# A change to a kernel

A Trainium2 kernel in raw Bass. Each change is traced through the code before it is run; then its result is given, and at the end why.

## The inputs

From the reference program:

~~~python
kernel_name = 'mk_vit_tower_cls_d2_tok_img1024_r4_d69e80'
~~~

The reference program's inputs, by name, type and shape:

~~~text
x: float32 [8, 512, 256, 4]
cls_tok: float32 [1, 1, 256]
L0_tok_weight: float32 [256, 4]
L0_tok_weighted_sum: float32 [256, 256]
L0_attn_sf_w: float32 [256, 256]
L0_attn_sf_b: float32 [256]
L0_attn_mask: float32 [256, 256]
L0_attn_wq: float32 [256, 256]
L0_attn_bq: float32 [256]
L0_attn_wk: float32 [256, 256]
L0_attn_bk: float32 [256]
L0_attn_wv: float32 [256, 256]
L0_attn_bv: float32 [256]
L0_attn_wo: float32 [256, 256]
L0_attn_bo: float32 [256]
L0_attn_ff1_w: float32 [1024, 256]
L0_attn_ff1_b: float32 [1024]
L0_attn_ff2_w: float32 [256, 1024]
L0_attn_ff2_b: float32 [256]
L0_attn_g1: float32 [256]
L0_attn_b1: float32 [256]
L0_attn_g2: float32 [256]
L0_attn_b2: float32 [256]
L0_attn_g3: float32 [256]
L0_attn_b3: float32 [256]
L0_ffn_w_gate: float32 [704, 256]
L0_ffn_w_up: float32 [704, 256]
L0_ffn_w_down: float32 [256, 704]
L1_attn_w_in: float32 [1024, 256]
L1_attn_b_in: float32 [1024]
L1_attn_w_conv: float32 [512, 1, 4]
L1_attn_b_conv: float32 [512]
L1_attn_w_xproj: float32 [32, 512]
L1_attn_w_dt: float32 [16, 512]
L1_attn_b_dt: float32 [16]
L1_attn_w_out: float32 [256, 512]
L1_ffn_W_qkv: float32 [256, 768]
L1_ffn_b_qkv: float32 [768]
L1_ffn_W_gate: float32 [256, 8]
L1_ffn_b_gate: float32 [8]
L1_ffn_W_experts: float32 [8, 256, 256]
L1_ffn_b_experts: float32 [8, 256]
~~~

## The kernel

This version passes the check below. Parts that the changes do not touch are left out, as marked.

~~~python
import concourse.bass as bass
from concourse import mybir
from contextlib import ExitStack
import numpy as np
FP32 = mybir.dt.float32
BF16 = mybir.dt.bfloat16
U32 = mybir.dt.uint32
ALU = mybir.AluOpType
ACT = mybir.ActivationFunctionType
AX = mybir.AxisListType.X
P = 128
B, S, D, DP1 = 8, 512, 256, 4
KD = D // P
NH, HD = 16, 16
# ... lines 15 to 19 left out
TB = S // P
# ... lines 21 to 39 left out
def past(eng, sem, value):
    if not isinstance(value, int) or value > 0:
        eng.wait_ge(sem, value)
class Chain:
    def __init__(self, eng, sem, base=0):
        self.eng, self.sem, self.base, self.n = eng, sem, base, 0
    def did(self, ins):
        ins.then_inc(self.sem, 1)
        self.n += 1
    def wait(self):
        self.eng.wait_ge(self.sem, self.base + self.n)
    def link(self, ins):
        self.did(ins)
        self.wait()
class Area:
# ... lines 55 to 57 left out
    def sb(self, name, shape, dt=FP32):
        return self.ctx.enter_context(self.nc.sbuf_tensor(f"{self.name}_{name}", shape, dt))
# ... lines 60 to 73 left out
class Ahead:
    def __init__(self, region, sem):
        self.region, self.sem, self.at, self.loads = region, sem, 0, []
    def take(self, *shape):
        n = int(np.prod(shape))
        view = self.region[:, self.at:self.at + n]
        self.at += n
        if len(shape) == 1:
            return view
        names = "abc"[:len(shape)]
        sizes = {m: shape[i] for i, m in enumerate(names)}
        return view.rearrange(f"p ({' '.join(names)}) -> p {' '.join(names)}", **sizes)
# ... lines 86 to 106 left out
def pass_constants(nc, env, io):
    a = Area(nc, "const")
    with a.ctx:
        s_in = a.sem("in")
        s_zero = a.sem("zero")
        block = a.block()
        @block.sync
        def _(sp):
            sp.dma_start(env.ident[:, :], io["ident"]).then_inc(s_in, 16)
            sp.dma_start(env.cols[:, :], io["cols"]).then_inc(s_in, 16)
            sp.wait_ge(s_zero, 1)
            sp.dma_start(env.h[0:B, 0, :], io["cls_tok"][0].to_broadcast([B, D])).then_inc(s_in, 16)
# ... lines 119 to 121 left out
        def _(dve):
            nc.vector.memset(env.h[:, 0, :], 0.0).then_inc(s_zero, 1)
# ... lines 124 to 126 left out
def pass_tokens(nc, env, io):
    a = Area(nc, "tok")
    KT = DP1 * KD
    ps = env.ps
    with a.ctx:
# ... lines 132 to 153 left out
        def _(sp):
            load_weight(sp, wsT[:, :, :], io["wsT"], s_w)
            sp.dma_start(wd[:, :, :], io["wdT"].rearrange("d o -> (d o)").rearrange("(a n) -> a n", a=1)
                         .to_broadcast([P, DP1 * D]).rearrange("p (d o) -> p d o", d=DP1)).then_inc(s_w, 16)
# ... lines 158 to 161 left out
            for s, u, n in tiles(sp):
                if known(s) == 0:
                    continue
                for half, used in enumerate((s_tok0, s_tok)):
                    if known(s) >= 3:
                        sp.wait_ge(used, s - 2)
                    ks = slice(half * KT // 2, (half + 1) * KT // 2)
                    sp.dma_start(xin[:, u, ks, :], io["xk"][s - 1, :, ks, :]).then_inc(s_xin[2 * half + u], 16)
# ... lines 170 to 228 left out
        def _(pool):
            pool.wait_ge(s_bc, 1)
            for s, u, n in tiles(pool):
# ... lines 232 to 240 left out
                ch.link(nc.gpsimd.tensor_tensor(t1[:, 3:4], t1[:, 2:3], env.eps[:, :], ALU.add))
# ... lines 242 to 245 left out
        def _(dve):
# ... lines 247 to 251 left out
            for k in range(KD):
                last = nc.vector.tensor_copy(b_rep[:, k, :], col(env, "b1", k).to_broadcast([P, P]))
# ... lines 254 to 261 left out
            for s, u, n in tiles(dve, 5):
                ch = Chain(dve, c_dve, s)
                if known(s) >= 1:
                    dve.wait_ge(s_h, s)
                ch.link(nc.vector.bn_stats(st[:, :], env.h[:, s, :]))
# ... lines 267 to 272 left out
                nc.vector.tensor_scalar(x0[:, u, :], env.h[:, s, :], mv[:, u, 0:1], rs[:, u, 0:1],
                                        ALU.subtract, ALU.mult).then_inc(s_x0, 1)
# ... lines 275 to 280 left out
class Norm:
# ... lines 282 to 304 left out
    def apply(self, dve, src, s, u, s_T):
# ... lines 306 to 308 left out
        self.nc.vector.tensor_scalar(self.z[:, u, :], src, self.mv[:, u, 0:1], self.rs[:, u:u + 1],
                                     ALU.subtract, ALU.mult).then_inc(self.s_z, 1)
QK_W = 4 * P
def pass_qkv(nc, env, io):
    a = Area(nc, "qkv")
    ps = env.ps
    with a.ctx:
# ... lines 316 to 322 left out
        rest = a.sb("rest", [P, 2, QK_W])
        parts = a.sb("parts", [P, 2, 3, QK_W], BF16)
        ln = Norm(nc, env, a)
        s_rep, s_pb, s_bias, s_fold, s_kbd = (a.sem(n) for n in ("rep", "pb", "bias", "fold", "kbd"))
        s_T, s_zT, s_qk, s_v, s_qkf, s_p0, s_rest, s_p1, s_p2, s_va, s_c, s_cls = (
            a.sem(n) for n in ("T", "zT", "qk", "v", "qkf", "p0", "rest", "p1", "p2", "va", "c", "cls"))
        s_out, s_vout, s_cout = a.sems("out", 2), a.sems("vout", 2), a.sems("cout", 2)
        s_took = a.sem("took")
# ... lines 331 to 334 left out
        def _(sp):
            def class_out(s, u):
                sp.wait_ge(s_cls, s)
                sp.sem_inc(s_took, 1)
                sp.dma_start(io["cls_w"][:, s - 1, :], cls_s[:, u, :]).then_inc(s_cout[u], 16)
            for s, u, n in tiles(sp, 5):
                sp.wait_ge(s_p2, s + 1)
                sp.dma_start(io["qk_parts"][:, :, :, s, :].rearrange("c m p t -> p (c m) t"),
                             parts[:, u, :, :].rearrange("p c (m t) -> p (c m) t", t=P)).then_inc(s_out[u], 16)
# ... lines 344 to 347 left out
            sp.wait_ge(s_out[0], 16 * ((NT + 1) // 2))
            sp.wait_ge(s_out[1], 16 * (NT // 2))
# ... lines 350 to 354 left out
        def _(pe):
# ... lines 356 to 389 left out
            def class_scores(s, u):
                pe.wait_ge(s_kbd, 1)
                pe.wait_ge(s_qkf, s + 1)
                if known(s) >= 3:
                    pe.wait_ge(s_cls, s - 2)
# ... lines 395 to 408 left out
        def _(act):
# ... lines 410 to 418 left out
            def take_qk(s, u, n):
# ... lines 420 to 431 left out
                if known(s) >= 2:
                    act.wait_ge(s_p2, s - 1)
                    act.wait_ge(s_out[u], 16 * n)
                nc.scalar.copy(parts[:, u, 0, :], qkf[:, u, :]).then_inc(s_p0, 1)
            def take_class(s, u, n):
# ... lines 437 to 439 left out
                nc.scalar.activation(cls_s[:, u, :], ps[0:NH, 6 + u, 0:P], ACT.Relu).then_inc(s_cls, 1)
# ... lines 441 to 450 left out
        def _(pool):
            def third(s, u):
                pool.wait_ge(s_p1, s + 1)
                nc.gpsimd.tensor_tensor(parts[:, u, 2, :], rest[:, u, :], parts[:, u, 1, :], ALU.subtract)\
# ... lines 455 to 462 left out
        def _(dve):
            for k in range(KD):
                last = nc.vector.tensor_copy(b_rep[:, k, :], col(env, "b2", k).to_broadcast([P, P]))
# ... lines 466 to 479 left out
            def split(s, u):
                dve.wait_ge(s_p0, s + 1)
                past(dve, s_p2, s - 1)
                nc.vector.tensor_tensor(rest[:, u, :], qkf[:, u, :], parts[:, u, 0, :], ALU.subtract).then_inc(s_rest, 1)
                dve.wait_ge(s_rest, s + 1)
                nc.vector.tensor_copy(parts[:, u, 1, :], rest[:, u, :]).then_inc(s_p1, 1)
# ... lines 486 to 510 left out
HG = 4
NG = NH // HG
HALF = NH // 2
PQ = (0, 0, 0, 1, 1, 2)
PK = (0, 1, 2, 0, 1, 0)
def load_half(sp, io, b, half, qs, ks, v, cls_w, sem):
    heads = slice(half * HALF, (half + 1) * HALF)
    for c in range(len(PQ)):
        for m, dst, part in ((half, qs, PQ[c]), (2 + half, ks, PK[c])):
# ... lines 520 to 525 left out
def pass_causal(nc, env, io):
    a = Area(nc, "causal")
    ps = env.ps
    R = HD * len(PQ)
    with a.ctx:
        qs = a.sb("qs", [R, 2, HALF, S], BF16)
        ks = a.sb("ks", [R, 2, HALF, S], BF16)
# ... lines 533 to 541 left out
        w = env.early[0][:, 0:HG * 2 * S].rearrange("p (j u t) -> p j u t", j=HG, u=2)
        ctx = a.sb("ctx", [P, 2, S])
        den = a.sb("den", [P, 2, TB, HG])
        s_w, s_z0, s_prod, s_c8, s_vps, s_vbd = (a.sem(n) for n in ("w", "z0", "prod", "c8", "vps", "vbd"))
        s_load = a.sems("load", 2)
        s_sc, s_relu, s_p = (a.sems(n, HG) for n in ("sc", "relu", "p"))
        s_pv, s_ctxs, s_t, s_o, c_dve = (a.sem(n) for n in ("pv", "ctxs", "t", "o", "c_dve"))
        block = a.block()
        STEPS = NG * TB
        @block.sync
        def _(sp):
# ... lines 553 to 556 left out
            for half in range(2):
                load_half(sp, io, 0, half, qs[:, half], ks[:, half], v[:, half], cls_w[:, half, :], s_load[half])
            env.ahead["mlp"].start(sp)
            with sp.Fori(1, B) as b:
                for half in range(2):
                    sp.wait_ge(s_pv, STEPS * (b - 1) + STEPS // 2 * (half + 1))
                    load_half(sp, io, b, half, qs[:, half], ks[:, half], v[:, half], cls_w[:, half, :], s_load[half])
        @block.tensor
        def _(pe):
# ... lines 566 to 573 left out
            def scores(b, g, kt):
                q = STEPS * b + TB * g + kt
                half, hh = g // 2, HG * (g % 2)
                if kt == 0 and g % 2 == 0:
                    pe.wait_ge(s_load[half], 16 * LOADS * (b + 1))
                for j in range(HG):
                    past(pe, s_p[j] if j % 2 else s_relu[j], q)
                    nc.tensor.matmul(ps[:, j, kt * P:S], ks[:, half, hh + j, kt * P:(kt + 1) * P],
                                     qs[:, half, hh + j, kt * P:S], start=True, stop=True).then_inc(s_sc[j], 1)
            def class_value(b, g):
                past(pe, s_ctxs, NG * b + g - 1)
                nc.tensor.matmul(ps[:, 4 + g % 2, :], vbd[:, HG * g:HG * (g + 1), :].rearrange("h a d -> h (a d)"),
                                 cls_w[:, g // 2, :], start=True, stop=False, skip_group_check=True)
            def values(b, g, kt):
                q = STEPS * b + TB * g + kt
                half, hh = g // 2, HG * (g % 2)
                bank = 4 + g % 2
                for j in range(HG):
                    pe.wait_ge(s_p[j], q + 1)
                    last = nc.tensor.matmul(ps[2 * HD * j:2 * HD * j + HD + 1, bank, kt * P:S],
                                            v[:, half, kt, (hh + j) * (HD + 1):(hh + j + 1) * (HD + 1)],
                                            w[:, j, kt % 2, 0:S - kt * P], start=False, stop=(kt == TB - 1),
                                            skip_group_check=True, tile_position=(0, 2 * HD * j))
                last.then_inc(s_pv, 1)
            def turn(b, g):
                n = NG * b + g
                pe.wait_ge(s_ctxs, n + 1)
                past(pe, s_o, n)
# ... lines 602 to 604 left out
                last.then_inc(s_t, 1)
            def batch(b, first=False):
                for g in range(NG):
                    for kt in range(TB):
# ... lines 609 to 614 left out
                        if g or kt:
                            values(b, g if kt else g - 1, kt - 1 if kt else TB - 1)
                        elif not first:
                            values(b - 1, NG - 1, TB - 1)
# ... lines 619 to 623 left out
            values(B - 1, NG - 1, TB - 1)
            turn(B - 1, NG - 1)
        @block.scalar
        def _(act):
            def weigh(b, g, kt):
                q = STEPS * b + TB * g + kt
                for j in (0, 2):
                    act.wait_ge(s_sc[j], q + 1)
                    past(act, s_pv, q - 1)
                    nc.scalar.activation(w[:, j, kt % 2, 0:S - kt * P], ps[:, j, kt * P:S], ACT.Relu).then_inc(s_relu[j], 1)
            def take(b, g):
                n = NG * b + g
                act.wait_ge(s_pv, TB * (n + 1))
                past(act, s_t, n - 1)
                nc.scalar.copy(ctx[:, g % 2, :], ps[:, 4 + g % 2, :]).then_inc(s_ctxs, 1)
            def batch(b, first=False):
                for g in range(NG):
                    for kt in range(TB):
                        weigh(b, g, kt)
                        if kt == 0:
                            if g:
                                take(b, g - 1)
                            elif not first:
                                take(b - 1, NG - 1)
# ... lines 648 to 650 left out
            take(B - 1, NG - 1)
        @block.gpsimd
        def _(pool):
            with pool.Fori(0, B) as b:
                for g in range(NG):
                    for kt in range(TB):
                        for j in (0, 2):
                            pool.wait_ge(s_relu[j], STEPS * b + TB * g + kt + 1)
                            nc.gpsimd.tensor_tensor(w[:, j, kt % 2, 0:P], w[:, j, kt % 2, 0:P], causal[:, 0:P],
                                                    ALU.mult).then_inc(s_p[j], 1)
        @block.vector
        def _(dve):
            ch = Chain(dve, c_dve)
            nc.vector.memset(vbd[:, :, :], 0.0)
            nc.vector.memset(env.o[:, 0, :], 0.0)
            ch.link(nc.vector.tensor_tensor(prod[:, :, :], env.qk0[:, 0:2, :], env.qk0[:, 2:4, :], ALU.mult))
            dve.sem_inc(s_prod, 1)
            dve.wait_ge(s_c8, 1)
            ch.link(nc.vector.tensor_scalar(c8[:, 0, :], ps[0:B, 6, 0:NH], 0.0, None, ALU.max))
            ch.link(nc.vector.tensor_scalar(c8[:, 1, :], c8[:, 0, :], 1e-9, None, ALU.add))
            ch.link(nc.vector.reciprocal(c8[:, 2, :], c8[:, 1, :]))
            ch.link(nc.vector.tensor_tensor(c8[:, 3, :], c8[:, 0, :], c8[:, 2, :], ALU.mult))
            dve.wait_ge(s_w, 64)
            nc.vector.tensor_tensor(env.o[0:B, 0, :].rearrange("p (h d) -> p h d", d=HD),
                                    v0[0:B, :].rearrange("p (h d) -> p h d", d=HD + 1)[:, :, 0:HD],
                                    c8[:, 3, :].rearrange("p (h a) -> p h a", a=1).to_broadcast([B, NH, HD]), ALU.mult)
# ... lines 677 to 680 left out
            def weigh(b, g, kt):
                q = STEPS * b + TB * g + kt
                for j in (1, 3):
                    dve.wait_ge(s_sc[j], q + 1)
                    past(dve, s_pv, q - 1)
                    nc.vector.scalar_tensor_tensor(w[:, j, kt % 2, 0:S - kt * P], ps[:, j, kt * P:S], 0.0,
                                                   causal[:, 0:S - kt * P], ALU.max, ALU.mult).then_inc(s_p[j], 1)
            def divide(b, g):
                n = NG * b + g
                dve.wait_ge(s_t, n + 1)
                sums = ps[:, 6, :].rearrange("p (t j d) -> p t j d", j=HG, d=2 * HD)
                ch = Chain(dve, c_dve, 5 + 2 * n)
                ch.link(nc.vector.tensor_scalar(den[:, 0, :, :], sums[:, :, :, HD:HD + 1].rearrange("p t j d -> p t (j d)"),
                                                1e-9, None, ALU.add))
                ch.link(nc.vector.reciprocal(den[:, 1, :, :], den[:, 0, :, :]))
                for t in range(TB):
                    o = env.o[:, 1 + TB * b + t, HG * HD * g:HG * HD * (g + 1)].rearrange("p (j d) -> p j d", d=HD)
                    last = nc.vector.tensor_tensor(o, sums[:, t, :, 0:HD],
                                                   den[:, 1, t, :].rearrange("p (j a) -> p j a", a=1)
                                                   .to_broadcast([P, HG, HD]), ALU.mult)
                last.then_inc(s_o, 1)
# ... lines 702 to 717 left out
class Quantizer:
    def __init__(self, ch, x, val, spacing, small):
# ... lines 720 to 722 left out
        self.ch, self.val, self.spacing = ch, val, spacing
        self.x_blocks, self.val_blocks = blocks(x), blocks(val)
        self.top, self.sc, self.ri, self.r1 = (small[:, i, 0:nb] for i in range(4))
        self.each = [v.rearrange("p (n a) -> p n a", a=1).to_broadcast([P, nb, BLK]) for v in (self.ri, self.sc)]
def round_blocks(nc, rows, done):
    for q in rows:
        q.ch.did(nc.vector.tensor_reduce(q.top, q.x_blocks, AX, ALU.max, apply_absolute_value=True))
# ... lines 730 to 750 left out
    for q, sem in zip(rows, done):
        q.ch.wait()
        nc.vector.tensor_tensor(q.val, q.val, q.spacing, ALU.subtract).then_inc(sem, 1)
RLINKS = 8
def pass_mlp(nc, env, io):
    a = Area(nc, "mlp")
    ps = env.ps
    KF = FF // P
    T_O, T_Z, X2, FA, FB, F2 = range(6)
    with a.ctx:
# ... lines 761 to 874 left out
        def _(dve):
# ... lines 876 to 893 left out
            def round_weights(n):
# ... lines 895 to 897 left out
                q = Quantizer(Chain(dve, c_w, RLINKS * n), piece, wv[:, :], wsp[:, :], w_small)
# ... lines 899 to 917 left out
def pass_fp4(nc, env, io):
    a = Area(nc, "fp4")
    ps = env.ps
    GW = I4 // 2
    T_Z, G0, U0, T_H, DN = 0, 1, 3, 5, 7
    with a.ctx:
# ... lines 924 to 1033 left out
        def _(pool):
# ... lines 1035 to 1040 left out
            def scale(s, u, rounded, val, small, free, out, done):
# ... lines 1042 to 1044 left out
                nc.gpsimd.tensor_tensor(blocks(out), blocks(val[:, u, :]),
                                        small[:, u, 1, :].rearrange("p (n a) -> p n a", a=1).to_broadcast([P, nb, BLK]),
# ... lines 1047 to 1065 left out
        def _(dve):
            nc.vector.memset(hq[:, I4:IP], 0.0)
            def row_z(s, u):
                dve.wait_ge(ln.s_z, s + 1)
                past(dve, s_zq, s - 1)
                return Quantizer(Chain(dve, c_z, RLINKS * s), ln.z[:, u, :], zv[:, u, :], zsp[:, u, :], z_small[:, u])
            def row_h(s, u):
                dve.wait_ge(s_hh, s + 1)
                past(dve, s_hq, s - 1)
                return Quantizer(Chain(dve, c_h, RLINKS * s), hh[:, u, :], hv[:, u, :], hsp[:, u, :], h_small[:, u])
# ... lines 1076 to 1096 left out
def pass_ssm_in(nc, env, io):
    a = Area(nc, "ssm")
    ps = env.ps
    X0, Z16, T0, PR = 0, 4, 5, 7
    H = DC - 1
    with a.ctx:
# ... lines 1103 to 1259 left out
        def _(dve):
# ... lines 1261 to 1271 left out
            def convolve(b):
                n = b + 1
                w = width(b)
                for m in range(MI):
                    ch = Chain(dve, c_dve, 4 + (DC - 1) * (MI * (n - 1) + m)) if w == S else None
# ... lines 1277 to 1282 left out
                    ch.link(nc.vector.tensor_scalar(cv[:, m, :], xb[:, m, 0:S], wc[0], None, ALU.mult))
                    for j in range(1, DC):
                        ins = nc.vector.scalar_tensor_tensor(cv[:, m, :], xb[:, m, j:j + S], wc[j], cv[:, m, :],
                                                             ALU.mult, ALU.add)
                        if j < DC - 1:
                            ch.link(ins)
# ... lines 1289 to 1293 left out
            ch = Chain(dve, c_dve)
# ... lines 1295 to 1297 left out
            dve.sem_inc(s_xb0, 1)
# ... lines 1299 to 1303 left out
def pass_scan(nc, env, io):
    a = Area(nc, "scan")
    ps = env.ps
    with a.ctx:
# ... lines 1308 to 1322 left out
        def _(act):
# ... lines 1324 to 1328 left out
            nc.scalar.activation(t[:, EX, :], t[:, ABS, :], ACT.Exp, scale=-1.0).then_inc(s_e, 1)
# ... lines 1330 to 1332 left out
            nc.scalar.activation(t[:, AA, :], t[:, M, :], ACT.Exp, scale=-1.0).then_inc(s_a, 1)
# ... lines 1334 to 1351 left out
        def _(dve):
            ch = Chain(dve, c_dve)
# ... lines 1354 to 1358 left out
            ch.link(nc.vector.tensor_scalar(t[:, U, :], x[:, DT_IN, :], b_dt[:, :], None, ALU.add))
            dve.wait_ge(s_l, 1)
            ch.link(nc.vector.scalar_tensor_tensor(t[:, DEL, :], t[:, U, :], 0.0, t[:, LN1, :], ALU.max, ALU.add))
            nc.vector.tensor_tensor(t[:, M, :], t[:, AABS, :], t[:, DEL, :], ALU.mult).then_inc(s_m, 1)
            ch.link(nc.vector.tensor_tensor(t[:, BX, :], x[:, B_IN, :], t[:, DEL, :], ALU.mult))
            ch.link(nc.vector.tensor_tensor(t[:, BX, :], t[:, BX, :], x[:, X_IN, :], ALU.mult))
            dve.wait_ge(s_a, 1)
            ch.link(nc.vector.tensor_tensor_scan(t[:, HS, :], t[:, AA, :], t[:, BX, :], 0.0, ALU.mult, ALU.add))
# ... lines 1367 to 1382 left out
def pass_moe(nc, env, io):
    a = Area(nc, "moe")
    ps = env.ps
    T_Z, QK, V, T_C, CS, E0, BE = 0, 1, 2, 3, 4, 5, 7
    with a.ctx:
# ... lines 1388 to 1394 left out
        rest = a.sb("rest", [P, 2, QK_W])
        parts = a.sb("parts", [P, 2, 3, QK_W], BF16)
# ... lines 1397 to 1404 left out
        s_T, s_zT, s_g, s_mx, s_ex, s_comb, s_qk, s_v, s_qkf, s_p0, s_rest, s_p1, s_p2, s_va, s_c, s_cs = (
            a.sem(n) for n in ("T", "zTs", "g", "mx", "ex", "comb", "qk", "vs", "qkfs", "p0", "rests", "p1", "p2", "va",
                               "c", "cs"))
        s_E, s_acc, s_TC, s_cT, s_be, s_beh, c_g = (a.sem(n) for n in ("E", "acc", "TC", "cTs", "be", "beh", "c_g"))
        s_out, s_vout = a.sems("out", 2), a.sems("vout", 2)
# ... lines 1410 to 1412 left out
        def _(sp):
            for s, u, n in tiles(sp, 5):
                sp.wait_ge(s_p2, s + 1)
                sp.dma_start(io["qk_parts"][:, :, :, s, :].rearrange("c m p t -> p (c m) t"),
                             parts[:, u, :, :].rearrange("p c (m t) -> p (c m) t", t=P)).then_inc(s_out[u], 16)
                sp.wait_ge(s_va, s + 1)
                sp.dma_start(io["v_all"][s], v[:, u, :, :].rearrange("p h d -> p (h d)")).then_inc(s_vout[u], 16)
            for u in range(2):
                sp.wait_ge(s_out[u], 16 * ((NT + 1 - u) // 2))
# ... lines 1422 to 1488 left out
        def _(act):
            act.wait_ge(s_fold, 1)
            def of(s, u, n):
                act.wait_ge(s_mx, s + 1)
                nc.scalar.activation(g[:, u, 1, :], g[:, u, 0, :], ACT.Exp, bias=g1[:, u, 0:1],
                                     accum_out=g1[:, u, 1:2]).then_inc(s_ex, 1)
                act.wait_ge(s_qk, s + 1)
                if known(s) >= 2:
                    act.wait_ge(s_p2, s - 1)
                    act.wait_ge(s_out[u], 16 * n)
# ... lines 1499 to 1508 left out
                nc.scalar.copy(parts[:, u, 0, :], qkf[:, u, :]).then_inc(s_p0, 1)
# ... lines 1510 to 1521 left out
        def _(pool):
            def third(s, u):
                pool.wait_ge(s_p1, s + 1)
                nc.gpsimd.tensor_tensor(parts[:, u, 2, :], rest[:, u, :], parts[:, u, 1, :], ALU.subtract)\
# ... lines 1526 to 1533 left out
        def _(dve):
# ... lines 1535 to 1539 left out
            def across(x):
                return x.rearrange("p (a j) -> p a j", a=1).to_broadcast([P, E, E])
            def down(x):
                return x.rearrange("p (i a) -> p i a", a=1).to_broadcast([P, E, E])
            def gate(s, u, n):
                ch = Chain(dve, c_g, GL * s)
                dve.wait_ge(s_v, s + 1)
                ch.link(nc.vector.tensor_tensor(g[:, u, 0, :], ps[:, V, D:D + E], b_g, ALU.add))
                nc.vector.tensor_reduce(g1[:, u, 0:1], g[:, u, 0, :], AX, ALU.max, negate=True).then_inc(s_mx, 1)
# ... lines 1549 to 1555 left out
                ch.link(nc.vector.reciprocal(g1[:, u, 2:3], g1[:, u, 1:2]))
                ch.link(nc.vector.tensor_scalar(g[:, u, 2, :], g[:, u, 1, :], g1[:, u, 2:3], None, ALU.mult))
                ch.link(nc.vector.tensor_tensor(rk[:, 0, :, :], across(g[:, u, 2, :]), down(g[:, u, 2, :]), ALU.is_gt))
                ch.link(nc.vector.tensor_tensor(rk[:, 1, :, :], across(g[:, u, 2, :]), down(g[:, u, 2, :]), ALU.is_equal))
                ch.link(nc.vector.tensor_tensor(rk[:, 2, :, :], rk[:, 1, :, :], lower, ALU.mult))
                ch.link(nc.vector.tensor_tensor(rk[:, 1, :, :], rk[:, 0, :, :], rk[:, 2, :, :], ALU.add))
                ch.link(nc.vector.tensor_reduce(rank[:, :], rk[:, 1, :, :], AX, ALU.add))
                ch.link(nc.vector.scalar_tensor_tensor(g[:, u, 3, :], rank[:, :], 1.5, g[:, u, 2, :], ALU.is_lt, ALU.mult))
                dve.sem_inc(s_comb, 1)
            def split(s, u):
                dve.wait_ge(s_p0, s + 1)
                nc.vector.tensor_tensor(rest[:, u, :], qkf[:, u, :], parts[:, u, 0, :], ALU.subtract).then_inc(s_rest, 1)
                dve.wait_ge(s_rest, s + 1)
                nc.vector.tensor_copy(parts[:, u, 1, :], rest[:, u, :]).then_inc(s_p1, 1)
            def keep_class():
# ... lines 1571 to 1573 left out
                for k in range(KD):
                    for w in range(2):
                        for t in range(TB):
                            last = nc.vector.tensor_tensor(
                                kq[:, k, :, w, :].rearrange("p (b t) h -> p b t h", t=TB)[:, :, t, :],
                                env.head_mask[:, k, :].rearrange("p (a h) -> p a h", a=1).to_broadcast([P, B, NH]),
                                env.qk0[:, 2 - 2 * w + k, :].rearrange("p (b a) -> p b a", a=1).to_broadcast([P, B, NH]),
                                ALU.mult)
                last.then_inc(s_kq, 1)
            def add_experts(s, u, pair):
                dve.wait_ge(s_E, 4 * s + pair + 1)
                for e in (2 * pair, 2 * pair + 1):
                    ins = nc.vector.scalar_tensor_tensor(env.h[:, s, :], ps[:, E0 + pair % 2, e % 2 * D:(e % 2 + 1) * D],
# ... lines 1587 to 1615 left out
MAXIMA = 4 * HALF
class Slot:
    def __init__(self, s, i=None):
        self.s, self.i = s, i
    def has(self, k):
        return self.i is not None or 0 <= self.s - k < UNITS
    def follows(self):
        return self.i is not None or self.s >= 3
    def n(self, k):
        return self.s - k if self.i is None else 4 * self.i + (self.s - k)
    def b(self, k):
        return (self.s - k) // 2 if self.i is None else 2 * self.i + (self.s - k) // 2
    def half(self, k):
        return (self.s - k) % 2
    def buf(self, k):
        return (self.s - k) % 4
    def turn(self, k):
        return (self.s - k) // 4 if self.i is None else self.i + (self.s - k) // 4
# ... lines 1634 to 1636 left out
    with eng.Fori(0, looped) as i:
        for s in range(4, 8):
            yield Slot(s, i)
    for s in range(4 + 4 * looped, UNITS + 2):
        yield Slot(s)
def pass_attend(nc, env, io):
    a = Area(nc, "attend")
    ps = env.ps
# ... lines 1645 to 1651 stand in the diff
        v = env.early[0][:, 0:4 * TB * VW].rearrange("p (a t f) -> p a t f", a=4, t=TB)
        w = env.x[:, 0:16, :].rearrange("p (j u a) d -> p j u (a d)", j=HG, u=2)
        vbd = env.x[0:HALF, 16:32, :].rearrange("p (b a) d -> p b (a d)", b=B)
        room = env.early[0][:, 4 * TB * VW:4 * TB * VW + 3 * S].rearrange("p (a t) -> p a t", t=S)
        vbdc = a.sb("vbdc", [HALF, 2, HALF * 2 * HD])
        v0 = a.sb("v0", [P, 2 * VW])
        own = a.sb("own", [HALF, HALF, HD + 1])
        pick = a.sb("pick", [P, B, HALF])
        prod = a.sb("prod", [P, KD, B])
        own_s = a.sb("own_s", [HALF, 2, B])
        mx = a.sb("mx", [P, TB, HALF])
        mm = a.sb("mm", [P, TB, HALF])
        side = a.sb("side", [P, TB, P])
        nparts = a.sb("nparts", [NR + HALF, 3, S], BF16)
        nrest = a.sb("nrest", [NR + HALF, S])
# ... lines 1667 to 1672 left out
        rc = a.sb("rc", [1, HALF])
        cls = a.sb("cls", [B, D])
        ctx, turned = room[:, 0:2, :], room[:, 2, :]
        den = a.sb("den", [P, TB, HG])
        o = a.sb("o", [P, 2, TB, HG * HD])
        s_w, s_one, s_prod, s_self, s_vb, s_vbd = (a.sem(n) for n in ("w", "one", "prods", "self", "vb", "vbds"))
        s_load, s_nmd = a.sems("load", 4), a.sems("nmd", 2)
        s_msc, s_mx, s_nm, s_A, s_AT, s_np, s_D1, s_P, s_ps, s_B, s_PT, s_C, s_t2, s_D, s_oc, s_oo = (
# ... lines 1681 to 1689 stand in the diff
        @block.sync
        def _(sp):
            sp.dma_start(v0[:, :], io["v_all"][0]).then_inc(s_w, 16)
            sp.dma_start(own[:, :, :], io["own"][0:HALF, 0:VW].rearrange("h (g d) -> h g d", d=HD + 1)).then_inc(s_w, 16)
            sp.dma_start(pick[:, :, :], io["row_pick"].rearrange("p (b h) -> p b h", h=NH)[:, :, 0:HALF]).then_inc(s_w, 16)
            def load(b, half, buf):
                for c in range(len(PQ)):
                    for m, dst, part in ((half, qs, PQ[c]), (2 + half, ks, PK[c])):
                        src = io["qk_parts"][part, m, :, bass.ds(1 + TB * b, TB), :].rearrange("(h d) n t -> d h (n t)", d=HD)
                        sp.dma_start(dst[HD * c:HD * (c + 1), buf, :, :], src).then_inc(s_load[buf], 16)
                sp.dma_start(v[:, buf, :, :], io["v_all"][bass.ds(1 + TB * b, TB), :, half * VW:(half + 1) * VW]
                             .rearrange("n p f -> p n f")).then_inc(s_load[buf], 16)
            def store(b):
                sp.wait_ge(s_o, NG * b + NG)
                sp.sem_inc(s_took, 1)
                sp.dma_start(io["out"][bass.ds(b, 1), 1:S + 1, :].rearrange("a (t p) d -> p (a t) d", p=P),
                             env.h[:, bass.ds(1 + TB * b, TB), :]).then_inc(s_out, 16)
            for n in range(4):
                load(n // 2, n % 2, n)
            for x in slots(sp, UNITS // 4 - 2):
                if x.has(1):
                    u = x.half(1)
                    sp.wait_ge(s_np, x.n(1) + 1)
                    past(sp, s_pv, STEPS * (x.n(1) - 1))
                    sp.sem_inc(s_took, 1)
                    for c in range(3):
                        sp.dma_start(qs[R + c:R + c + 1, x.buf(1), :, :], nparts[NR:NR + HALF, c, :]).then_inc(s_nmd[u], 16)
                    sp.dma_start(vbdc[:, u, :], vbd[:, bass.ds(x.b(1), 1), u * HALF * 2 * HD:(u + 1) * HALF * 2 * HD]
                                 .rearrange("h a f -> h (a f)")).then_inc(s_nmd[u], 16)
                if x.has(2) and (x.i is not None or x.s + 2 < UNITS):
                    sp.wait_ge(s_pv, STEPS * (x.n(2) + 1))
                    sp.sem_inc(s_took, 1)
                    load(x.b(-2), x.half(2), x.buf(2))
                if x.has(1):
                    sp.wait_ge(s_oc, x.n(1) + 1)
                    sp.sem_inc(s_took, 1)
                    sp.dma_start(io["o_cls"][bass.ds(x.b(1), 1), u * HALF * HD:(u + 1) * HALF * HD],
                                 oc[:, :, :].rearrange("p h d -> p (h d)")).then_inc(s_oo, 16)
                if x.follows() and x.half(3) == 1:
                    store(x.b(3))
            sp.wait_ge(s_oo, 16 * UNITS)
            sp.dma_start(cls[:, :], io["o_cls"]).then_inc(s_w, 16)
            store(B - 1)
            sp.wait_ge(s_cls, 1)
            sp.dma_start(io["out"][:, 0, :], env.h[0:B, 0, :]).then_inc(s_out, 16)
            sp.wait_ge(s_out, 16 * (B + 1))
        @block.tensor
        def _(pe):
            pe.wait_ge(s_prod, 1)
            for half in range(2):
                for m in range(KD):
                    last = nc.tensor.matmul(ps[0:HALF, MISC, half * B:(half + 1) * B],
                                            env.head_mask[:, m, half * HALF:(half + 1) * HALF], prod[:, m, :],
                                            start=(m == 0), stop=(m == KD - 1))
            last.then_inc(s_self, 1)
            pe.wait_ge(s_w, 48)
            for b in range(B):
                past(pe, s_vbd, b - 1)
                nc.tensor.matmul(ps[0:HALF, MX + b % 2, 0:2 * VW], pick[:, b, :], v0[:, :], start=True, stop=True)\
# ... lines 1749 to 1758 stand in the diff
                    if x.i is None and x.s == 2:
# ... lines 1760 to 1767 stand in the diff
                if kt == 0:
                    past(pe, s_ctxs, 2 * n + g)
                    nc.tensor.matmul(ps[:, CTX, :], vbdc[:, half, 2 * HD * HG * g:2 * HD * HG * (g + 1)],
                                     cw[:, half, :], start=True, stop=False, skip_group_check=True)
            def values(n, half, buf, k):
                g, kt = k // TB, k % TB
                for j in range(HG):
                    pe.wait_ge(s_p[j], STEPS * n + k + 1)
                    last = nc.tensor.matmul(ps[2 * HD * j:2 * HD * j + HD + 1, CTX, :],
                                            v[:, buf, kt, (HG * g + j) * (HD + 1):(HG * g + j + 1) * (HD + 1)],
                                            w[:, j, kt % 2, :], start=False, stop=(kt == TB - 1),
                                            skip_group_check=True, tile_position=(0, 2 * HD * j))
                last.then_inc(s_pv, 1)
            def turn(group, parity, before, count):
                pe.wait_ge(s_ctxs, group + 1)
                past(pe, before, count)
                for t in range(TB):
                    last = nc.tensor.transpose(ps[:, MISC, t * P:(t + 1) * P], ctx[:, parity, t * P:(t + 1) * P],
                                               env.ident[:, :])
# ... lines 1787 to 1793 stand in the diff
                    for t in range(TB):
                        last = nc.tensor.transpose(ps[:, MISC, t * P:(t + 1) * P], side[:, t, :], env.ident[:, :])
# ... lines 1796 to 1802 stand in the diff
                    for t in range(TB):
                        last = nc.tensor.transpose(ps[:, MISC, t * HALF:(t + 1) * HALF], pc[:, t * P:(t + 1) * P],
                                                   env.ident[0:HALF, 0:HALF])
                    last.then_inc(s_B, 1)
                if k == 5 and x.has(1):
                    pe.wait_ge(s_PT, c + 1)
                    pe.sem_inc(s_took, 1)
                    for t in range(TB):
                        last = nc.tensor.matmul(ps[0:HALF, MISC, 0:VW], pT[:, t, :], v[:, x.buf(1), t, :],
                                                start=(t == 0), stop=(t == TB - 1))
                    last.then_inc(s_C, 1)
                if k == 6 and x.has(2):
                    turn(2 * x.n(2), 0, *((s_t2, c + 1) if x.has(1) else (s_n, 2 * x.n(2))))
                if k == 7 and x.has(1):
                    pe.wait_ge(s_t2, c + 1)
                    past(pe, s_n, 2 * x.n(2) + 1)
                    pe.sem_inc(s_took, 1)
                    nc.tensor.matmul(ps[0:1, MISC, 0:VW], env.ones[0:HALF, 0:1], t1[:, 1, :, :].rearrange("h g d -> h (g d)"),
                                     start=True, stop=True).then_inc(s_D, 1)
# ... lines 1822 to 1838 stand in the diff
        @block.scalar
        def _(act):
            def take(group, parity):
                act.wait_ge(s_pv, TB * (group + 1))
                past(act, s_t, group - 1)
                nc.scalar.copy(ctx[:, parity, :], ps[:, CTX, :]).then_inc(s_ctxs, 1)
            for x in slots(act):
                c, u = x.n(1), x.half(1)
                for k in range(STEPS):
                    kt = k % TB
                    if x.has(2):
# ... lines 1850 to 1875 stand in the diff
                            .then_inc(s_PT, 1)
            take(2 * UNITS - 1, 1)
        @block.gpsimd
        def _(pool):
            def add(group, parity, b, g):
                pool.wait_ge(s_n, group + 1)
                pool.sem_inc(s_took, 1)
# ... lines 1883 to 1891 stand in the diff
                    add(2 * x.n(2), 0, x.b(2), 2 * x.half(2))
            end = Slot(UNITS - 1)
            add(2 * UNITS - 1, 1, end.b(0), 2 * end.half(0) + 1)
        @block.vector
        def _(dve):
            nc.vector.memset(side[:, :, :], 0.0)
            nc.vector.tensor_tensor(prod[:, :, :], env.qk0[:, 0:2, :], env.qk0[:, 2:4, :], ALU.mult).then_inc(s_prod, 1)
            dve.wait_ge(s_self, 1)
            nc.vector.tensor_copy(own_s[:, :, :].rearrange("h a b -> h (a b)"), ps[0:HALF, MISC, 0:2 * B])
            dve.wait_ge(s_w, 48)
            dve.wait_ge(s_zero, 1)
            for b in range(B):
                dve.wait_ge(s_vb, b + 1)
                for half in range(2):
                    last = nc.vector.tensor_tensor(
                        vbd[:, b, half * HALF * 2 * HD:(half + 1) * HALF * 2 * HD].rearrange("h (g d) -> h g d", d=2 * HD)[:, :, 0:HD + 1],
                        ps[0:HALF, MX + b % 2, half * VW:(half + 1) * VW].rearrange("p (h d) -> p h d", d=HD + 1),
                        own[:, :, :], ALU.mult)
                last.then_inc(s_vbd, 1)
            def largest(x):
                n = x.n(0)
                dve.wait_ge(s_mx, MAXIMA * (n + 1))
                past(dve, s_A, n)
                rows = bass.ds(TB * x.b(0), TB)
                at = x.half(0) * HALF
                env.take_wait_dve()
                nc.vector.tensor_tensor(mm[:, :, :], mx[:, :, :], env.cs[:, rows, at:at + HALF], ALU.max).then_inc(c_max, 1)
                dve.wait_ge(c_max, n + 1)
                env.take_wait_dve()
# ... lines 1921 to 1946 stand in the diff
                ch.link(nc.vector.tensor_tensor(t1[:, 0, :, :], ps[0:HALF, MISC, 0:VW].rearrange("p (h d) -> p h d", d=HD + 1),
                                                own[:, :, :], ALU.mult))
                own_v = vbd[:, bass.ds(x.b(1), 1), u * HALF * 2 * HD:(u + 1) * HALF * 2 * HD]\
                    .rearrange("p a (h d) -> p (a h) d", d=2 * HD)[:, :, 0:HD + 1]
                nc.vector.scalar_tensor_tensor(t1[:, 1, :, :], own_v, m1[:, 3:4], t1[:, 0, :, :],
# ... lines 1952 to 1958 stand in the diff
                ch.link(nc.vector.reciprocal(rc[:, :], row[:, :, HD:HD + 1].rearrange("p h a -> p (h a)")))
                nc.vector.tensor_tensor(oc[:, :, :], row[:, :, 0:HD],
                                        rc[:, :].rearrange("p (h a) -> p h a", a=1).to_broadcast([1, HALF, HD]),
                                        ALU.mult).then_inc(s_oc, 1)
            def divide(group, parity):
                dve.wait_ge(s_t, group + 1)
                past(dve, s_o, group - 1)
# ... lines 1966 to 1984 stand in the diff
                        class_own(x)
                    if k == 6 and x.has(2):
                        divide(2 * x.n(2), 0)
                if x.has(0):
                    largest(x)
                if x.has(1):
                    class_divide(x)
            divide(2 * UNITS - 1, 1)
            dve.wait_ge(s_w, 64)
            nc.vector.tensor_tensor(env.h[0:B, 0, :], env.h[0:B, 0, :], cls[:, :], ALU.add).then_inc(s_cls, 1)
# ... lines 1995 to 2013 left out
        env.ps = keep.ctx.enter_context(nc.psum_tensor("ps", [P, 8, 512], FP32))
# ... lines 2015 to 2117 left out
~~~

## The check

Each version is built for the chip and then run in the instruction-level simulator with its race detector on. The run must end, and the outputs must be finite and agree with the reference within bounds. A version can fail by a data race, a semaphore race, a deadlock, NaN or inf, wrong values, a read of memory that it has not written, or a refusal by the build. The simulator fills memory that was never written with NaN and refuses most reads of bytes that still belong to an earlier tile. The race detector takes semaphore waits and drains, with what follows from them, as order. Queue order serves between TensorE's matmuls and transposes, except in the row-tile case below; on another engine it does not order a compute instruction's write after an earlier compute instruction's read, whatever the distance. It also counts as data races, when nothing orders them, two engines on one PSUM bank and 32-partition quadrant, reads included; two matmuls from different row tiles of one tiling mode into one bank and quadrant; and two Pool instructions in which different Q7 cores both read or both write the same 16 partitions, the cores being counted from each operand's start partition. A wait on an engine's compute instruction covers its earlier compute instructions. Most reads of SBUF or PSUM bytes last written under another tensor's name are refused, padding included.

## Change 1, to the kernel above

~~~diff
--- before.py
+++ after.py
@@ -1645,7 +1645,8 @@
     R = HD * len(PQ)
     VW = HALF * (HD + 1)
     KR, NR, QR = 0, 32, 64
-    CTX, MISC, MX = 4, 5, 6
+    RING = 3
+    SC, MX, CTX, MISC = 0, RING, 2 * RING, 2 * RING + 1
     with a.ctx:
         qs = env.o.bitcast(BF16)[0:R + 3, 0:NT - 1, :].rearrange("p (a h) t -> p a h t", a=4)
         ks = a.sb("ks", [R + 3, 4, HALF, S], BF16)
@@ -1681,9 +1682,9 @@
             a.sem(n) for n in ("msc", "mxs", "nm", "A", "AT", "np", "D1", "P", "pss", "B", "PT", "C", "t2", "D",
                                "ocs", "oo"))
         s_sc, s_p = (a.sems(n, HG) for n in ("sc", "p"))
-        s_pv, s_ctxs, s_t, s_n, s_o, c_max, c_cls, c_div, s_cw, s_took, s_zero, s_cls, s_out = (
+        s_pv, s_ctxs, s_t, s_n, s_o, c_max, c_cls, c_div, s_cw, s_took, s_zero, s_cls, s_out, c_parts = (
             a.sem(n) for n in ("pv", "ctxs", "t", "n", "os", "c_max", "c_cls", "c_div", "cws", "took", "zero",
-                               "cls", "out"))
+                               "cls", "out", "c_parts"))
         block = a.block()
         STEPS = 2 * TB
         LOADED = 16 * (2 * len(PQ) + 1)
@@ -1749,10 +1750,11 @@
                     .then_inc(s_vb, 1)
             pe.wait_ge(s_vbd, B)
             def max_scores(x, h, t):
-                if h == 0 and t == 0:
+                i = TB * h + t
+                if i == 0:
                     pe.wait_ge(s_load[x.buf(0)], LOADED * (x.turn(0) + 1))
-                past(pe, s_mx, MAXIMA * x.n(0) + 4 * h + t - 1)
-                nc.tensor.matmul(ps[:, MX + t % 2, :], qs[0:R, x.buf(0), h, t * P:(t + 1) * P], ks[0:R, x.buf(0), h, :],
+                past(pe, s_mx, MAXIMA * x.n(0) + (i - RING + 1 if i >= RING else (-1, 0, 0)[i]))
+                nc.tensor.matmul(ps[:, MX + i % RING, :], qs[0:R, x.buf(0), h, t * P:(t + 1) * P], ks[0:R, x.buf(0), h, :],
                                  start=True, stop=True).then_inc(s_msc, 1)
             def scores(x, k, j):
                 if k == 0 and j == 0:
@@ -1760,8 +1762,12 @@
                         pe.wait_ge(s_one, 1)
                     pe.wait_ge(s_nmd[x.half(2)], 64 * (x.b(2) + 1))
                 g, kt = k // TB, k % TB
-                past(pe, s_p[j], STEPS * x.n(2) + k)
-                nc.tensor.matmul(ps[:, j, :], ks[:, x.buf(2), HG * g + j, kt * P:(kt + 1) * P],
+                i = HG * k + j
+                if i >= RING:
+                    pe.wait_ge(s_p[(i - RING) % HG], STEPS * x.n(2) + (i - RING) // HG + 1)
+                else:
+                    past(pe, s_p[(2, 3, 1)[i]], STEPS * x.n(2))
+                nc.tensor.matmul(ps[:, SC + i % RING, :], ks[:, x.buf(2), HG * g + j, kt * P:(kt + 1) * P],
                                  qs[:, x.buf(2), HG * g + j, :], start=True, stop=True).then_inc(s_sc[j], 1)
             def class_values(n, half, k):
                 g, kt = k // TB, k % TB
@@ -1787,7 +1793,7 @@
                 last.then_inc(s_t, 1)
             def side_work(x, k):
                 c = x.n(1)
-                if k == 0 and x.has(1):
+                if k == 1 and x.has(1):
                     pe.wait_ge(s_nm, c + 1)
                     past(pe, s_oc, c)
                     past(pe, s_n, 2 * x.n(2) - 1)
@@ -1796,7 +1802,7 @@
                     last.then_inc(s_A, 1)
                 if k == 2 and x.follows():
                     turn(2 * x.n(2) - 1, 1, *((s_AT, c + 1) if x.has(1) else (s_oc, UNITS)))
-                if k == 3 and x.has(1):
+                if k == 4 and x.has(1):
                     pe.wait_ge(s_P, c + 1)
                     past(pe, s_n, 2 * x.n(2))
                     pe.sem_inc(s_took, 1)
@@ -1822,17 +1828,18 @@
             for x in slots(pe):
                 for k in range(STEPS):
                     for j in range(HG):
-                        if j == 2:
+                        if j == 2 and k and x.has(2):
+                            class_values(x.n(2), x.half(2), k - 1)
+                        if j == 3:
+                            if k and x.has(2):
+                                values(x.n(2), x.half(2), x.buf(2), k - 1)
+                            if k == 0 and x.follows():
+                                values(x.n(3), x.half(3), x.buf(3), STEPS - 1)
                             side_work(x, k)
                         if x.has(0):
                             max_scores(x, k, j)
                         if x.has(2):
                             scores(x, k, j)
-                    if k and x.has(2):
-                        class_values(x.n(2), x.half(2), k - 1)
-                        values(x.n(2), x.half(2), x.buf(2), k - 1)
-                    if k == 0 and x.follows():
-                        values(x.n(3), x.half(3), x.buf(3), STEPS - 1)
             end = Slot(UNITS - 1)
             values(end.n(0), end.half(0), end.buf(0), STEPS - 1)
             turn(2 * UNITS - 1, 1, s_n, 2 * UNITS - 1)
@@ -1850,26 +1857,27 @@
                         q = STEPS * x.n(2) + k
                         past(act, s_pv, q - 1)
                         for j in range(HG):
+                            if j == 3 and k == 0 and x.follows():
+                                take(2 * x.n(2) - 1, 1)
+                            if j == 3 and k == 4:
+                                take(2 * x.n(2), 0)
                             act.wait_ge(s_sc[j], q + 1)
-                            nc.scalar.activation(w[:, j, kt % 2, :], ps[:, j, :], ACT.Exp).then_inc(s_p[j], 1)
-                    if k == 0 and x.follows():
-                        take(2 * x.n(2) - 1, 1)
-                    if k == 4 and x.has(2):
-                        take(2 * x.n(2), 0)
-                    if k == 0 and x.has(1):
+                            nc.scalar.activation(w[:, j, kt % 2, :], ps[:, SC + (HG * k + j) % RING, :], ACT.Exp)\
+                                .then_inc(s_p[j], 1)
+                    if k == 1 and x.has(1):
                         act.wait_ge(s_A, c + 1)
                         past(act, s_D1, c)
                         nc.scalar.copy(turned, ps[:, MISC, :]).then_inc(s_AT, 1)
                         act.wait_ge(s_AT, c + 1)
                         nc.scalar.activation(cw[:, u, :], turned[QR:QR + HALF, :], ACT.Exp).then_inc(s_cw, 1)
-                    if k == 2 and x.has(1):
+                    if k == 3 and x.has(1):
                         act.wait_ge(s_D1, c + 1)
                         past(act, s_B, c)
                         past(act, s_t2, c)
                         nc.scalar.activation(m1[:, 3:4], own_s[:, u, bass.ds(x.b(1), 1)], ACT.Exp, bias=m1[:, 2:3])\
                             .then_inc(s_ps, 1)
                         nc.scalar.activation(pc[:, :], turned[KR:KR + HALF, :], ACT.Exp, bias=m1[:, 2:3]).then_inc(s_P, 1)
-                    if k == 3 and x.has(1):
+                    if k == 4 and x.has(1):
                         act.wait_ge(s_B, c + 1)
                         past(act, s_C, c)
                         nc.scalar.copy(pT[:, :, :], ps[:, MISC, 0:TB * HALF].rearrange("p (t h) -> p t h", h=HALF))\
@@ -1883,9 +1891,24 @@
                 rows = bass.ds(1 + TB * b, TB)
                 hs = env.h[:, rows, HG * HD * g:HG * HD * (g + 1)]
                 nc.gpsimd.tensor_tensor(hs, hs, o[:, parity, :, :], ALU.add).then_inc(s_o, 1)
+            def parts(x):
+                c = x.n(1)
+                ch = Chain(pool, c_parts, 3 * c)
+                pool.wait_ge(s_AT, c + 1)
+                if x.i is not None or c >= 1:
+                    pool.wait_ge(s_nmd[1 - x.half(1)], 64 * (x.b(2) + 1))
+                pool.sem_inc(s_took, 1)
+                minus = turned[NR:NR + HALF, :]
+                rest, p = nrest[NR:NR + HALF, :], [nparts[NR:NR + HALF, i, :] for i in range(3)]
+                ch.link(nc.gpsimd.tensor_copy(p[0], minus))
+                ch.link(nc.gpsimd.tensor_tensor(rest, minus, p[0], ALU.subtract))
+                ch.link(nc.gpsimd.tensor_copy(p[1], rest))
+                nc.gpsimd.tensor_tensor(p[2], rest, p[1], ALU.subtract).then_inc(s_np, 1)
             nc.gpsimd.memset(vbd[:, :, :], 0.0).then_inc(s_zero, 1)
             nc.gpsimd.memset(ks[R:R + 3, :, :, :], 1.0).then_inc(s_one, 1)
             for x in slots(pool):
+                if x.has(1):
+                    parts(x)
                 if x.follows():
                     add(2 * x.n(2) - 1, 1, x.b(3), 2 * x.half(3) + 1)
                 if x.has(2):
@@ -1921,26 +1944,18 @@
                 nc.vector.tensor_tensor(side[:, :, QR:QR + HALF], env.cs[:, rows, at:at + HALF], mm[:, :, :], ALU.subtract)
                 nc.vector.tensor_scalar(side[:, :, NR:NR + HALF], mm[:, :, :], -1.0, None, ALU.mult)
                 nc.vector.tensor_copy(side[:, :, KR:KR + HALF], env.cs[:, rows, NH + at:NH + at + HALF]).then_inc(s_nm, 1)
-            CL = 5 + 1 + 1
-            def parts(x):
+            CL = 2 + 1 + 1
+            def class_max(x):
                 c = x.n(1)
                 ch = Chain(dve, c_cls, CL * c)
                 dve.wait_ge(s_AT, c + 1)
-                if x.i is not None or c >= 1:
-                    dve.wait_ge(s_nmd[1 - x.half(1)], 64 * (x.b(2) + 1))
-                minus = turned[NR:NR + HALF, :]
-                rest, p = nrest[NR:NR + HALF, :], [nparts[NR:NR + HALF, i, :] for i in range(3)]
-                ch.link(nc.vector.tensor_copy(p[0], minus))
-                ch.link(nc.vector.tensor_tensor(rest, minus, p[0], ALU.subtract))
-                ch.link(nc.vector.tensor_copy(p[1], rest))
-                nc.vector.tensor_tensor(p[2], rest, p[1], ALU.subtract).then_inc(s_np, 1)
                 past(dve, s_P, c)
                 ch.link(nc.vector.reduce_max(m1[:, 0:1], turned[KR:KR + HALF, :], AX))
                 ch.link(nc.vector.tensor_tensor(m1[:, 1:2], m1[:, 0:1], own_s[:, x.half(1), bass.ds(x.b(1), 1)], ALU.max))
                 nc.vector.tensor_scalar(m1[:, 2:3], m1[:, 1:2], -1.0, None, ALU.mult).then_inc(s_D1, 1)
             def class_own(x):
                 c, u = x.n(1), x.half(1)
-                ch = Chain(dve, c_cls, CL * c + 5)
+                ch = Chain(dve, c_cls, CL * c + 2)
                 dve.wait_ge(s_C, c + 1)
                 dve.wait_ge(s_ps, c + 1)
                 past(dve, s_D, c)
@@ -1952,7 +1967,7 @@
                                                ALU.mult, ALU.add).then_inc(s_t2, 1)
             def class_divide(x):
                 c = x.n(1)
-                ch = Chain(dve, c_cls, CL * c + 6)
+                ch = Chain(dve, c_cls, CL * c + 3)
                 dve.wait_ge(s_D, c + 1)
                 past(dve, s_oo, 16 * c)
                 row = ps[0:1, MISC, 0:VW].rearrange("p (h d) -> p h d", d=HD + 1)
@@ -1966,19 +1981,18 @@
                 sums = ps[:, MISC, :].rearrange("p (t j d) -> p t j d", j=HG, d=2 * HD)
                 nc.vector.reciprocal(den[:, :, :], sums[:, :, :, HD:HD + 1].rearrange("p t j d -> p t (j d)")).then_inc(c_div, 1)
                 dve.wait_ge(c_div, group + 1)
-                for t in range(TB):
-                    last = nc.vector.tensor_tensor(o[:, parity, t, :].rearrange("p (j d) -> p j d", d=HD), sums[:, t, :, 0:HD],
-                                                   den[:, t, :].rearrange("p (j a) -> p j a", a=1)
-                                                   .to_broadcast([P, HG, HD]), ALU.mult)
-                last.then_inc(s_n, 1)
+                nc.vector.tensor_tensor(o[:, parity, :, :].rearrange("p t (j d) -> p t j d", d=HD), sums[:, :, :, 0:HD],
+                                        den[:, :, :].rearrange("p t (j a) -> p t j a", a=1)
+                                        .to_broadcast([P, TB, HG, HD]), ALU.mult).then_inc(s_n, 1)
             for x in slots(dve):
                 for k in range(STEPS):
                     if x.has(0):
                         for t in range(TB):
-                            dve.wait_ge(s_msc, MAXIMA * x.n(0) + 4 * k + t + 1)
-                            nc.vector.tensor_reduce(mx[:, t, k:k + 1], ps[:, MX + t % 2, :], AX, ALU.max).then_inc(s_mx, 1)
-                    if k == 1 and x.has(1):
-                        parts(x)
+                            dve.wait_ge(s_msc, MAXIMA * x.n(0) + TB * k + t + 1)
+                            nc.vector.tensor_reduce(mx[:, t, k:k + 1], ps[:, MX + (TB * k + t) % RING, :], AX, ALU.max)\
+                                .then_inc(s_mx, 1)
+                    if k == 2 and x.has(1):
+                        class_max(x)
                     if k == 2 and x.follows():
                         divide(2 * x.n(2) - 1, 1)
                     if k == 5 and x.has(1):
~~~

### Trace

1. The hunks.
- Banks: `SC, MX, CTX, MISC` become 0, 3, 6, 7. Scores use banks 0-2, maxima banks 3-5. The `s_vb` prologue moves to banks 3 and 4.
- New semaphore `c_parts`.
- `max_scores`: bank `MX + i % RING`, new `s_mx` waits.
- `scores`: bank `SC + i % RING`, new `s_p` waits.
- `side_work`: the `side` transposes move to k=1, the `pc` transposes to k=4.
- PE loop: `class_values` before j=2; `values` and `side_work` before j=3.
- ACT: `take` moves before j=3; the side copies move to k=1, 3, 4.
- Pool: new `parts` (`turned`, `nrest`, `nparts`, `s_np`, `s_took`).
- DVE: `class_max`, `CL` = 4, chain bases 0, 2, 3; one four-dimensional multiply in `divide`; the reduce reads the ring.

2. Sizes. TB=4, STEPS=8, HG=4, MAXIMA=32. The slot indices (n up to 2B-1) give UNITS=16. Each unit has 32 score matmuls, i = 0..31.

3. Maxima ring. Does a matmul overwrite a bank still being reduced? For i≥3 the wait `32n + i - 2` covers reduces 0..i-3, and i-3 is the bank's last reader. At the unit boundary bank offset 0 was last used by i=30 (needs 32n-1, given -1), offset 1 by i=31 (32n, given 0), offset 2 by i=29 (32n-2, given 0). DVE reads `(TB * k + t) % RING`, the same bank. The last unit's i=31 waits for 480+29=509 of 512. Sound.

4. Score ring. i=3 waits `s_p[0] >= 8n+1`, the exp of i=0 in bank 0. i=17 waits `s_p[2] >= 8n+4`, the exp of i=14 (k=3, j=2), and both use bank 2. At the boundary i=0 needs old i=30 (j=2), i=1 old i=31 (j=3), i=2 old i=29 (j=1): the tuple `(2, 3, 1)` at 8n matches. ACT reads the same bank after `s_sc[j] >= q+1`.

5. `w[:, j, kt % 2]`: the exp of step q waits `past(act, s_pv, q - 1)`, which covers `values` of q-2. That call now sits at step q-1, j=3, and needs only the exps of q-2. No cycle.

6. CTX, bank 6. `take(2n, 0)` at ACT k=4, j=3 waits `s_pv >= 8n+4`, that is `values(k-1=3)` at PE k=4, j=3, which needs only step 3's exps. `class_values(n, half, 4)` runs at PE k=5, j=2 and waits `s_ctxs >= 2n+1`. ACT reaches that take after exp(4,2), whose score was issued earlier. Likewise `take(2n-1, 1)` at k=0, j=3 precedes `class_values(.., 0)` at k=1, j=2. In slot 2 `follows()` is false and `past` gets 0. The take's `past(act, s_t, group - 1)` points to turns of earlier steps. In slot 17 `has(2)` still holds, so the nested take is still issued: 32 takes in all.

7. MISC, bank 7, in PE order, with n2 = c-1:
- k=1 transposes wait `s_oc >= c` and `s_n >= 2n2-1` (the divide after the previous k=6 turn).
- k=2 turn waits `s_AT >= c+1`.
- k=4 waits `s_n >= 2n2`, the divide of group 2n2-1.
- k=5 waits `s_PT`, k=6 `s_t2`, k=7 `s_n >= 2n2+1`.
Each reader precedes the next writer through a printed wait.

8. Deadlock walk, slot 4 (n0=4, c=3, n2=2). PE k=1, j=3 waits `s_nm >= 4`, from `largest` of slot 3, and `s_oc >= 3`, from slot 3's `class_divide`. Both are independent of slot 4. ACT k=1 end copies `turned`. PE k=2, j=3 turns group 3, after only `max_scores(2,0..2)`. `max_scores(2,3)` (i=11) follows the turn, and the turn waits only on ACT. DVE finishes k=2's reduces, runs `class_max`, then `divide(3)`, which waits `s_t >= 4`, given, and `s_o >= 2`, from slot 3's first add. ACT k=3 end waits `s_D1 >= 4`. To reach it, PE must pass `max_scores(3,3)` (i=15), which needs 13 reduces. DVE reaches k=3 after `divide(3)`, so that holds. PE k=4, j=3 gets `s_P` and `s_n >= 4`; ACT k=4 end gets `s_B`. From k=5 the waits resolve in the same way.

9. Pool and sync cycle. `parts` in slot 4 waits `s_nmd[0] >= 64*(b(2)+1) = 128`. Unit 2's four DMAs are issued in sync slot 3 after `s_np >= 3` and `s_pv >= 8`; units 0 and 2 give 128. Sync slot 3's `store(0)` waits `s_o >= 4`, that is add(3), which follows `parts` in Pool slot 4. Those DMAs come before the store, so nothing loops. Sync slot 4 issues unit 3's DMAs after that store and after `s_pv >= 16`, which arrives at PE slot 4, k=0. PE slot 5 needs them only later.

10. The removed DVE block takes with it the `s_nmd` wait, three links and the `s_np` increment; all reappear on Pool. `CL`: two links in `class_max`, one in `class_own` at base +2, one in `class_divide` at base +3, total 4. `c_parts` takes three links per unit at base 3c.

11. Who keeps ACT's next write of `turned` behind Pool's read? The copy for c+1 waits `s_A >= c+2` and `s_D1 >= c+1`. `s_D1` used to follow the DVE reads of `turned[NR:..]`; it now covers only `reduce_max`. Other path: Pool `parts(c)` increments `s_np` on its last instruction, sync waits `s_np >= c+1` and issues DMAs on `s_nmd`, PE waits `s_nmd` at k=0, j=0 of the next slot, then the k=1 transposes increment `s_A`. In slot s+1, n(2)=s-1=c, and `has(2)` holds for s+1≥2. The first case, c=0 in slot 1 and the copy in slot 2, is covered by `s_nmd[0] >= 64`. The order follows from waits.

12. `nparts` and `nrest` overwritten by `parts(c+1)`: the DMA reads finish before `s_nmd`. That wait also follows `s_np`, so the previous `p[2]` read of `rest` is ordered. For c=1 it is `s_nmd[0] >= 64`, unit 0's count. `minus` is written under the same view before `s_AT`.

13. Pool legality and the Q7 rule. All operands of `parts` are SBUF and start at partition 32, eight partitions; no PSUM. Counted from the start partition, core 0 touches partitions 32-39. The neighbouring `add` instructions start at partition 0 on `env.h` and `o`, where core 2 serves 32-47. The rule names different cores both reading or both writing "the same 16 partitions". `add(2n2-1)` follows `p[2]` with only `pool.wait_ge(s_n, ..)`. For slot 4 that is `divide(3)`, which depends on the k=2 turn and not on `s_np >= 4`. So `p[2]` (core 0 reads and writes 32-39) and `add` (core 2 reads and writes 32-47) have no wait between them. The Trainium skill, GPSIMD Engine Reference, states that consecutive Pool instructions are no barrier between cores. As the check words it, the rule is on partitions, and it does not require the same bytes. This pair first arises in slot 3. An earlier pair exists: `memset(ks[R:R + 3])` starts at partition 96 and `memset(vbd)` at 0, touching other partitions than each other; `parts(0)` follows `s_zero` through `s_vbd`. Those are clear.

14. `divide`: one PSUM input, fp32, three free dimensions, `den` ordered by `c_div`; `o` guarded by `s_o`. The PSUM read has the same extent as before.

15. Weighing. Rings, chain counts and waits close, and no cycle appears. The open finding is step 13: Pool work at partition 32 now stands unordered beside full-width `add` instructions, which matches the stated Q7 rule. If that rule is applied only to overlapping bytes, the version passes, with step 11's `turned` write as the riskiest access, closed by the `s_nmd` wait in `scores`. On the printed wording the forecast is a data race between `p[2]` and the following `add`.

Verdict before the run: it fails with a data race (chance of passing: 40 in 100).

### Result

The version failed with a data race.

~~~text
RaceCondition: Serialization hazard (Pool instruction with Q7 core 0 reading SBUF partitions 32-47 then Pool instruction with Q7 core 2 reading SBUF partitions 32-47): the earlier instruction is Pool instruction #1162 and engine Pool is only synchronized with Pool instructions through #1161 when the current instruction issues; two Q7 cores both reading, or both writing, the same 16 SBUF partitions at the same time can corrupt data and hang the Pool engine (seen on trn2 hardware). Make the Pool engine wait for the earlier instruction's completion before it issues the current one.
Earlier instruction:
I-11053 :  PL TensorTensor wait:S[attend_c_parts]>=6 out=[dt.bfloat16@attend_nparts_set+50176:[[1536, 8], [1, 512]]] in=[dt.float32@attend_nrest_set+16384:[[512, 8], [1, 512]], dt.bfloat16@attend_nparts_set+49664:[[1536, 8], [1, 512]]] op=AluOpType.subtract  update:S[attend_np]++1
Current instruction:
I-11056 :  PL TensorTensor out=[dt.float32@keep_h_set+256:[[8448, 128], [256, 4], [1, 64]]] in=[dt.float32@keep_h_set+256:[[8448, 128], [256, 4], [1, 64]], dt.float32@attend_o_set:[[512, 128], [1, 256]]] op=AluOpType.add  update:S[attend_os]++1
~~~

## Trying a fix

Step 13 found it: #1162 is `p[2]` on core 0, and the unsynchronized core-2 reader is `add`. `attend_c_parts>=6` puts it at c=1, slot 2, group 0. A Pool wait on `s_np` cures it; the reverse pair, `add` before the next `parts`, needs one on `s_o`.

~~~diff
--- before.py
+++ after.py
@@ -1895,4 +1895,5 @@
                 c = x.n(1)
                 ch = Chain(pool, c_parts, 3 * c)
+                past(pool, s_o, 2 * x.n(2) - 1)
                 pool.wait_ge(s_AT, c + 1)
                 if x.i is not None or c >= 1:
@@ -1905,4 +1906,5 @@
                 ch.link(nc.gpsimd.tensor_copy(p[1], rest))
                 nc.gpsimd.tensor_tensor(p[2], rest, p[1], ALU.subtract).then_inc(s_np, 1)
+                pool.wait_ge(s_np, c + 1)
             nc.gpsimd.memset(vbd[:, :, :], 0.0).then_inc(s_zero, 1)
             nc.gpsimd.memset(ks[R:R + 3, :, :, :], 1.0).then_inc(s_one, 1)
~~~

`s_np >= c + 1` completes `p[2]` before any later `add`. Before `parts` in slot s, groups 0 to 2s-6 have been added, so `s_o >= 2s-5`, which is `2 * x.n(2) - 1`; slots 1 and 2 give negative counts and skip. Both waits name increments already queued on Pool, so no cycle is added. The remaining risk is a second race, hidden so far, in the moved ring or side work. Chance of passing: 82 in 100.

The patched version passed the check.

The pass confirms that the two completion waits together satisfy the check; the patched version was not run on a chip. The patch cures the fault: each wait orders Pool work whose cores share partitions. Neither wait was run alone. For the reverse pair no message was seen, but in the printed code no other wait puts the last `add` of one slot before `p[0]` of the next: `s_AT` and `s_nmd` do not follow that `add`. All of `parts` stays on Pool; given up is the overlap of Q7 cores between `parts` and the neighbouring `add` instructions.

## Why change 1 failed

The deciding rule comes from the check: two unordered Pool instructions race when different Q7 cores, counted from each operand's start partition, both read or both write the same 16 partitions. Before the change `parts` ran on VectorE. Now it runs on Pool with operands that start at partition 32, while every `add` starts at partition 0.

On trn2, such a pair has been seen to corrupt data and hang the engine, as the message says; whether the cores meet depends on timing.

The trace in hindsight. The forecast was right. Step 13 decided it, and the result settles step 15's doubt: the rule needs no overlapping bytes.

Step 13's "first arises in slot 3" holds only for `add(2n2-1)`; the reported pair is `p[2]` and `add(0, 0, ..)` in slot 2. It left out the reverse order, `add` then the next `p[0]`, which the patched version also orders.

Step 9 is false twice. "Sync slot 3's `store(0)`": `half(3)` is 0 there, so `store(0)` is in slot 4. "unit 3's DMAs after that store": they come before it. No deadlock follows.

Step 2 inferred UNITS=16; its definition is left out.

To carry over. When work moves onto Pool, count the cores from each operand's start partition. Where another Pool instruction, before or after it and adjacent or not, has a different core read, or write, the same 16 partitions that the moved work reads, or writes, look for a wait that orders the two, even on unrelated tensors, and include the peeled first slots.
